# Reordered start-up of the first pair: second-half value projections, weight splitting and the third image's embedding

A Trainium2 kernel in raw Bass, reviewed for correctness before it was run.

## The reference

~~~python
import numpy as np
import jax
import jax.numpy as jnp
def _softmax(x, axis=-1):
    return jax.nn.softmax(x, axis=axis)
def _gelu(x):
    return jax.nn.gelu(x, approximate=True)
def _silu(x):
    return jax.nn.silu(x)
def _sigmoid(x):
    return jax.nn.sigmoid(x)
def _layernorm(x, axis=-1, eps=1e-05):
    m = jnp.mean(x, axis=axis, keepdims=True)
    v = jnp.var(x, axis=axis, keepdims=True)
    return (x - m) / jnp.sqrt(v + eps)
def _scatter_add(tgt, idx, src, axis=0):
    return tgt.at[idx].add(src)
def _segment_sum(src, seg, n):
    return jax.ops.segment_sum(src, seg, n)
kernel_name = 'mk_vit_tower_d1_tok_img1024_r4_4554fd'
def setup_inputs(seed: int=0):
    np.random.seed(seed)
    _w = jnp.asarray
    def _rec_inputs():
        import jax
        import jax.numpy as jnp
        _rk = jax.random.key(seed)
        x = -0.00011082 + 0.999858 * jax.random.normal(jax.random.fold_in(_rk, 1), (16, 5, 128, 128), jnp.float32)
        return x
    x = _rec_inputs()
    def _L0_tok_setup():
        import jax, jax.numpy as jnp
        import numpy as np
        PATCH = 8
        EPS = 1e-05
        def _patchify(x):
            B, C, H, Wd = x.shape
            p = PATCH
            x = x.reshape(B, C, H // p, p, Wd // p, p)
            x = x.transpose(0, 2, 4, 1, 3, 5)
            return x.reshape(B, H // p * (Wd // p), C * p * p)
        key = jax.random.key(seed)
        k1, k2 = jax.random.split(key)
        B, C, H, W_ = (32, 5, 128, 128)
        in_feat, embed_dim = (C * PATCH * PATCH, 256)
        x = jax.random.normal(k1, (B, C, H, W_), dtype=jnp.float32)
        W = jax.random.normal(k2, (in_feat, embed_dim), dtype=jnp.float32) * (1.0 / np.sqrt(in_feat))
        gamma = jnp.ones((embed_dim,), dtype=jnp.float32)
        return {'x': x, 'W': W, 'gamma': gamma}
    _L0_tok_all = _L0_tok_setup()
    _L0_tok_in = {k: v for k, v in _L0_tok_all.items() if k in ('W', 'gamma')}
    del _L0_tok_all
    def _L0_attn_setup():
        import jax, jax.numpy as jnp
        import numpy as np
        B, S, D_MODEL = (2, 512, 256)
        H, D = (16, 64)
        D_INNER = H * D
        EPS = 1e-05
        key = jax.random.key(seed)
        ks = jax.random.split(key, 10)
        sc = 0.02
        return {'x': jax.random.normal(ks[0], (B, S, D_MODEL), dtype=jnp.float32), 'Wq': jax.random.normal(ks[1], (D_MODEL, D_INNER), dtype=jnp.float32) * sc, 'Wk': jax.random.normal(ks[2], (D_MODEL, D_INNER), dtype=jnp.float32) * sc, 'Wv': jax.random.normal(ks[3], (D_MODEL, D_INNER), dtype=jnp.float32) * sc, 'Wg': jax.random.normal(ks[4], (D_MODEL, D_INNER), dtype=jnp.float32) * sc, 'Wa': jax.random.normal(ks[5], (D_MODEL, H), dtype=jnp.float32) * sc, 'ba': jax.random.normal(ks[6], (H,), dtype=jnp.float32) * sc, 'Wo': jax.random.normal(ks[7], (D_INNER, D_MODEL), dtype=jnp.float32) * sc, 'gn_w': jnp.ones((D_INNER,), dtype=jnp.float32), 'gn_b': jnp.zeros((D_INNER,), dtype=jnp.float32)}
    _L0_attn_all = _L0_attn_setup()
    _L0_attn_in = {k: v for k, v in _L0_attn_all.items() if k in ('Wq', 'Wk', 'Wv', 'Wg', 'Wa', 'ba', 'Wo', 'gn_w', 'gn_b')}
    del _L0_attn_all
    def _L0_ffn_setup():
        import jax, jax.numpy as jnp
        import numpy as np
        EMBED_DIM = 256
        HIDDEN_DIM = 1024
        NUM_EXPERTS = 8
        TOP_K = 2
        key = jax.random.key(seed)
        ks = jax.random.split(key, 4)
        std1 = float(np.sqrt(2.0 / EMBED_DIM))
        std2 = float(np.sqrt(2.0 / HIDDEN_DIM))
        x = jax.random.normal(ks[0], (1, 512, EMBED_DIM), dtype=jnp.float32)
        w_router = jax.random.normal(ks[1], (EMBED_DIM, NUM_EXPERTS), dtype=jnp.float32) * 0.02
        w1 = jax.random.normal(ks[2], (NUM_EXPERTS, EMBED_DIM, HIDDEN_DIM), dtype=jnp.float32) * std1
        b1 = jnp.zeros((NUM_EXPERTS, HIDDEN_DIM), dtype=jnp.float32)
        w2 = jax.random.normal(ks[3], (NUM_EXPERTS, HIDDEN_DIM, EMBED_DIM), dtype=jnp.float32) * std2
        b2 = jnp.zeros((NUM_EXPERTS, EMBED_DIM), dtype=jnp.float32)
        return {'x': x, 'w_router': w_router, 'w1': w1, 'b1': b1, 'w2': w2, 'b2': b2}
    _L0_ffn_all = _L0_ffn_setup()
    _L0_ffn_in = {k: v for k, v in _L0_ffn_all.items() if k in ('w_router', 'w1', 'b1', 'w2', 'b2')}
    del _L0_ffn_all
    return {'x': x, 'L0_tok_W': _L0_tok_in['W'], 'L0_tok_gamma': _L0_tok_in['gamma'], 'L0_attn_Wq': _L0_attn_in['Wq'], 'L0_attn_Wk': _L0_attn_in['Wk'], 'L0_attn_Wv': _L0_attn_in['Wv'], 'L0_attn_Wg': _L0_attn_in['Wg'], 'L0_attn_Wa': _L0_attn_in['Wa'], 'L0_attn_ba': _L0_attn_in['ba'], 'L0_attn_Wo': _L0_attn_in['Wo'], 'L0_attn_gn_w': _L0_attn_in['gn_w'], 'L0_attn_gn_b': _L0_attn_in['gn_b'], 'L0_ffn_w_router': _L0_ffn_in['w_router'], 'L0_ffn_w1': _L0_ffn_in['w1'], 'L0_ffn_b1': _L0_ffn_in['b1'], 'L0_ffn_w2': _L0_ffn_in['w2'], 'L0_ffn_b2': _L0_ffn_in['b2']}
def reference(x, L0_tok_W, L0_tok_gamma, L0_attn_Wq, L0_attn_Wk, L0_attn_Wv, L0_attn_Wg, L0_attn_Wa, L0_attn_ba, L0_attn_Wo, L0_attn_gn_w, L0_attn_gn_b, L0_ffn_w_router, L0_ffn_w1, L0_ffn_b1, L0_ffn_w2, L0_ffn_b2):
    import jax
    import jax.numpy as jnp
    def _L0_tok_ref(x, W, gamma):
        import jax, jax.numpy as jnp
        import numpy as np
        PATCH = 8
        EPS = 1e-05
        def _patchify(x):
            B, C, H, Wd = x.shape
            p = PATCH
            x = x.reshape(B, C, H // p, p, Wd // p, p)
            x = x.transpose(0, 2, 4, 1, 3, 5)
            return x.reshape(B, H // p * (Wd // p), C * p * p)
        tokens = _patchify(x)
        h = jnp.einsum('bnf,fd->bnd', tokens, W)
        mu = jnp.mean(h, axis=-1, keepdims=True)
        var = jnp.mean(jnp.square(h - mu), axis=-1, keepdims=True)
        out = (h - mu) * jax.lax.rsqrt(var + EPS) * gamma
        return out
    def _L0_attn_ref(x, Wq, Wk, Wv, Wg, Wa, ba, Wo, gn_w, gn_b):
        import jax, jax.numpy as jnp
        import numpy as np
        B, S, D_MODEL = (2, 512, 256)
        H, D = (16, 64)
        D_INNER = H * D
        EPS = 1e-05
        b, s, _ = x.shape
        q = jax.nn.silu(jnp.einsum('bsm,md->bsd', x, Wq).reshape(b, s, H, D).transpose(0, 2, 1, 3))
        k = jax.nn.silu(jnp.einsum('bsm,md->bsd', x, Wk).reshape(b, s, H, D).transpose(0, 2, 1, 3))
        v = jnp.einsum('bsm,md->bsd', x, Wv).reshape(b, s, H, D).transpose(0, 2, 1, 3)
        log_alpha = -jax.nn.softplus(jnp.einsum('bsm,mh->bsh', x, Wa) + ba)
        cum = jnp.cumsum(log_alpha, axis=1).transpose(0, 2, 1)
        diff = cum[:, :, :, None] - cum[:, :, None, :]
        causal = jnp.tril(jnp.ones((s, s), dtype=bool))
        decay = jnp.exp(jnp.where(causal, diff, -jnp.inf))
        attn = jnp.einsum('bhid,bhjd->bhij', q, k) * decay
        o = jnp.einsum('bhij,bhjd->bhid', attn, v)
        o = o.transpose(0, 2, 1, 3)
        mean = jnp.mean(o, axis=(1, 3), keepdims=True)
        var = jnp.var(o, axis=(1, 3), keepdims=True)
        o = (o - mean) / jnp.sqrt(var + EPS)
        o = o * gn_w.reshape(H, D) + gn_b.reshape(H, D)
        o = o.reshape(b, s, H * D)
        gate = jax.nn.sigmoid(jnp.einsum('bsm,md->bsd', x, Wg))
        return jnp.einsum('bsd,dm->bsm', o * gate, Wo)
    def _L0_ffn_ref(x, w_router, w1, b1, w2, b2):
        import jax, jax.numpy as jnp
        import numpy as np
        EMBED_DIM = 256
        HIDDEN_DIM = 1024
        NUM_EXPERTS = 8
        TOP_K = 2
        orig_shape = x.shape
        xf = x.reshape(-1, EMBED_DIM)
        logits = xf @ w_router
        probs = jax.nn.softmax(logits, axis=-1)
        topk_w, topk_idx = jax.lax.top_k(probs, TOP_K)
        mask = jax.nn.one_hot(topk_idx, NUM_EXPERTS, dtype=xf.dtype)
        weights = jnp.sum(topk_w[..., None] * mask, axis=1)
        h = jnp.einsum('te,ieh->tih', xf, w1) + b1
        h = jax.nn.gelu(h)
        out = jnp.einsum('tih,ihe->tie', h, w2) + b2
        out = jnp.sum(out * weights[..., None], axis=1)
        return out.reshape(orig_shape)
    h = _L0_tok_ref(x, L0_tok_W, L0_tok_gamma)
    h = h + _L0_attn_ref(_layernorm(h, axis=-1), L0_attn_Wq, L0_attn_Wk, L0_attn_Wv, L0_attn_Wg, L0_attn_Wa, L0_attn_ba, L0_attn_Wo, L0_attn_gn_w, L0_attn_gn_b)
    h = h + _L0_ffn_ref(_layernorm(h, axis=-1), L0_ffn_w_router, L0_ffn_w1, L0_ffn_b1, L0_ffn_w2, L0_ffn_b2)
    return h
_drawn_inputs = setup_inputs
def setup_inputs(seed=0):
    import zlib
    import numpy as np
    out = dict(_drawn_inputs(seed))
    spreads = {'L0_tok_gamma': (1.0, 0.2),
     'L0_attn_gn_w': (1.0, 0.2),
     'L0_attn_gn_b': (0.0, 0.1),
     'L0_ffn_b1': (0.0, 0.355),
     'L0_ffn_b2': (0.0, 0.363)}
    factors = {'L0_attn_ba': 4.91}
    for name, (base, spread) in spreads.items():
        noise = np.random.default_rng([zlib.crc32(name.encode()), seed]).standard_normal(out[name].shape)
        drawn = base * np.exp(spread * noise) if base else spread * noise
        out[name] = jnp.asarray(drawn.astype(out[name].dtype))
    for name, factor in factors.items():
        out[name] = (out[name] * factor).astype(out[name].dtype)
    return out
~~~

## The kernel before

This version passed the check below.

Parts that the change does not touch are left out, as marked.

~~~python
from collections import namedtuple
from contextlib import ExitStack
import numpy as np
import concourse.bass as bass
from concourse import mybir
F32 = mybir.dt.float32
F32R = mybir.dt.float32r
I32 = mybir.dt.int32
U32 = mybir.dt.uint32
ALU = mybir.AluOpType
ACT = mybir.ActivationFunctionType
AX = mybir.AxisListType
P = 128
B = 16
S = 256
NS = S // P
C, PATCH, SIDE = 5, 8, 128
FEAT = C * PATCH * PATCH
KT = FEAT // P
KREM = FEAT - KT * P
E = 256
EC = E // P
H, D = 16, 64
DI = H * D
NP = DI // P
X = 8
HID = 1024
HC = HID // P
TOPK = 2
T = B * S
NPR = B // 2
TP = 2 * NS
GC = NP // 2
RING = 5
EPS = 1e-5
BLK = 256
BS = BLK // P
CAP = T + BLK
NBLK = -(-T // BLK)
NGEL = 4
WQ = 4
YB = (BS + 1) // 2
HB = 4
NF = 4
N1 = 10
NU = 9
N2 = (T * TOPK // P + X - 1 - NU) // 2 - N1
NB = N1 + N2 - NF
NL = NB - NU
NT = N1 + N2 + NU
UB = T // BLK
Blk = namedtuple("Blk", "j par n b r r1 w1n w2n")
NUM, WT, EX = E, E + 1, E + 3
EW = E + 5
LW = S + P
SP2 = 2 * S
def vit_layer(nc, xT, w_tok, gamma, wq, wk, wv, wg, wa, ba, wo, gn_w, gn_b,
# ... lines 58 to 60 left out
    with ExitStack() as ctx:
        def sb(name, shape, dt=F32):
            return ctx.enter_context(nc.sbuf_tensor(name, shape, dt))
        def sem(name):
            return ctx.enter_context(nc.semaphore(name))
        h_d = nc.dram_tensor("h_scratch", (B, P, NS * E), F32).ap()
        cum_d = nc.dram_tensor("cum_scratch", (NPR, 2, H, LW), F32).ap()
        lists_d = nc.dram_tensor("expert_rows", (X * CAP + BLK, EW), F32).ap()
# ... lines 69 to 83 left out
        with nc.sbuf_tensor("big_w", [P, 20480], F32) as big_w:
# ... lines 85 to 102 left out
        with nc.sbuf_tensor("xt_lo", [P, KT + 1, S], F32R) as xt_lo:
            pass
        xt = sb("xt", [P, KT + 1, S])
        with nc.sbuf_tensor("wt_lo", [P, KT + 1, E], F32R) as wt_lo:
# ... lines 107 to 109 left out
        with nc.sbuf_tensor("big_lo", [P, 8192], F32R) as big_lo:
# ... lines 111 to 165 left out
        def embed_bank(n):
            return {1: 1, 2: 7}.get(n, 6)
        gst = sb("gst", [P, NP, 2, 3])
        gm = sb("gm", [P, GC, 2])
# ... lines 170 to 250 left out
        bank = [ctx.enter_context(nc.psum_tensor(f"bank{i}", [P, 512], F32)) for i in range(8)]
# ... lines 252 to 256 left out
        dec_in0 dec_in1 dec_in2 dec_in3 dec_in4 causal exp_done
        v_ps v_done q_ps k_ps g_ps tq_done tk_done tg_done sq_done sk_done s_ps mult_done o_ps o_done gst_done
        gn1_ps gn_step gt2_done gn2_ps gv_done gr_done yn_done gate_done yh_done yl_done
        wo_ps hb_in h2a_done h2_done h2_out b_st b_ve b_rs b_xn x2_ps x2_done lg_ps lg_done top_done topi_done ntop_done
# ... lines 261 to 266 left out
        M = {n: sem(n) for n in names}
# ... lines 268 to 286 left out
        LAST = NF + NL
# ... lines 288 to 298 left out
        ROUNDS = NU // 2
        SCAT = 16 * NS * TOPK
        EARLY = 5
        SPAN = range(-2, NPR)
        W_ATT = [wq, wv, wk, wg, wo]
        w_parts = [wsp[0], wsp[2], wsp[1], wsp[3], wo_sp]
        PIECES = [(0, 0), (1, 0), (2, 0), (3, 0), (0, 1), (1, 1), (2, 1), (3, 1), (4, 0)]
# ... lines 306 to 668 left out
        def _(act):
# ... lines 670 to 726 left out
            def tanh_g(p, c):
# ... lines 728 to 730 left out
                have(act, "gate_done", 4 * (p - 1) + c // 2 + 1)
                act.activation(tg[:, c, :], bank[2][:, :], ACT.Tanh, scale=0.5).then_inc(M["tg_done"], 1)
            def keep_v(p, i, source):
                t, n = i % TP, i // TP
                act.wait_ge(M["v_ps"], 2 * TP * p + i + 1)
                have(act, "o_ps", 2 * NP * (p - 1) + (2 * GC if n == 0 else 2 * NP))
                if p == 0 and t >= NS and n == 0:
                    act.wait_ge(M["tok_ps"], 2)
                act.activation(v_sb[:, t, n * 512:(n + 1) * 512], bank[source][:, :], ACT.Copy).then_inc(M["v_done"], 1)
            def decay(p, c, u):
                n = 2 * NP * p + 2 * c + u
# ... lines 742 to 810 left out
                active(whole(j), c, gel_u[c], BLK)
            def active_one(k, c):
                act.wait_ge(M["y_ps"], k.j - 1)
                active(k, c, gel_1[c], P)
            def activated(k, c):
                if not isinstance(k.b, int) or HC * k.b + c - NGEL + 1 > 0:
                    act.wait_ge(M["gl_done"], HC * k.b + max(c - NGEL + 1, 0))
                active(k, c, gel[c % NGEL], BLK)
            def hidden_hi(k, c):
                act.wait_ge(M["gel_done"], HC * k.j + c + 1)
                act.wait_ge(M["y_half" if c < HC // 2 else "y_ps"], k.j)
                act.activation(g_sp[0][:, c, :], gel[c % NGEL], ACT.Copy).then_inc(M["gh_done"], 1)
            def last_step(p):
                nxt = pair(p + 1)
                keep_o(p, 6)
                if pair(p + 2) or not nxt:
                    y_hi(p, 0, 0)
                if nxt:
                    tanh_g(p + 1, 0)
                    if not pair(p + 2):
                        y_hi(p, 0, 0)
                    y_hi(p, 0, 1)
                    tanh_q(p + 1, 0)
                    keep_v(p + 1, 0, 2)
                    tanh_k(p + 1, 0)
                    keep_v(p + 1, 1, 2)
                    decay(p + 1, 0, 0)
                    decay(p + 1, 0, 1)
                else:
                    x_early(0)
                    keep_o(p, 7)
                    y_hi(p, 0, 1)
                    active_early(0, 0)
            def step(p, c):
                nxt, post, routed = pair(p + 1), pair(p - 1), pair(p - 2)
                if c == 7:
                    last_step(p)
                    return
                if c > 0:
                    keep_o(p, c - 1)
                elif post:
                    keep_o(p - 1, 7)
                if c == 4 and nxt:
                    keep_xnT(2 * p + 3)
                if c == 6 and post:
                    keep_x2(2 * p - 2)
                if c == 5 and nxt:
                    softplus(p + 1)
                if c == 1 and nxt:
                    patches_hi(2 * p + 3)
                late = c in (1, 3, 5) or (p, c) == (0, 0)
                if not late:
                    decay(p, c + 1, 0)
                tanh_g(p, c + 1)
                if c == 4 and pair(p + 2):
                    patches_hi(2 * p + 4)
                if c in (1, 2) and post:
                    affined(p - 1, 1, c - 1)
                if c == 6:
                    affined(p, 0, 0)
                tanh_q(p, c + 1)
                if c == 0 and p > 0:
                    keep_v(p, 2, 2)
                if c in (1, 2, 3):
                    keep_v(p, {1: 4, 2: 6, 3: 7}[c], 2)
                if c == 3 and post:
                    y_hi(p - 1, 1, 1)
                tanh_k(p, c + 1)
                if p == 0 and c < 3:
                    weight_hi(*((2, 1), (3, 1), (4, 0))[c])
                if c == 0 and p > 0:
                    keep_v(p, 3, 2)
                if c == 1:
                    keep_v(p, 5, 2)
                if c == 6 and nxt:
                    keep_cum(p + 1)
                    xn_hi(p + 1)
                if c == 6 and post:
                    keep_x2(2 * p - 1)
                if c == 1 and nxt:
                    keep_xnT(2 * p + 2)
                if late:
                    decay(p, c + 1, 0)
                decay(p, c + 1, 1)
                if c == 0 and routed:
                    top_exp(2 * p - 4)
                    top_exp(2 * p - 3)
                if c == 2 and post:
                    y_hi(p - 1, 1, 0)
                if c == 3 and nxt:
                    scaled_h(2 * p + 3)
                if c == 6:
                    affined(p, 0, 1)
                if c == 1 and nxt:
                    scaled_h(2 * p + 2)
            weight_hi(0, 0)
            weight_hi(1, 0)
            keep_xnT(0)
            keep_xnT(1)
            xn_hi(0)
            weight_hi(2, 0)
            softplus(0)
            tanh_q(0, 0)
            keep_v(0, 0, 2)
            keep_cum(0)
            weight_hi(3, 0)
            keep_v(0, 1, 3)
            scaled_h(0)
            keep_v(0, 2, 4)
            keep_v(0, 3, 5)
            scaled_h(1)
            tanh_k(0, 0)
            weight_hi(0, 1)
            tanh_g(0, 0)
            weight_hi(1, 1)
            token_weights_hi()
            decay(0, 0, 0)
            decay(0, 0, 1)
            for p in range(NPR):
                for c in range(NP):
                    step(p, c)
            for c in range(1, 5):
                active_early(0, c)
            active_early(0, 5)
            affined(NPR - 1, 1, 0)
            active_early(0, 6)
            affined(NPR - 1, 1, 1)
            active_early(0, 7)
            x_early(1)
            y_hi(NPR - 1, 1, 0)
            y_hi(NPR - 1, 1, 1)
            top_exp(2 * NPR - 4)
            top_exp(2 * NPR - 3)
            for c in range(HC // 2):
                active_early(1, c)
            keep_x2(2 * NPR - 2)
# ... lines 947 to 1016 left out
        def _(pe):
# ... lines 1018 to 1046 left out
                                               start=(s == 0 and k == 0 and j == 0), stop=(k == KT and j == 1), skip_group_check=True)
                mm.then_inc(M["tok_ps"], 1)
            def turn(n):
                pe.wait_ge(M["s1_u"], NS * (n + 1))
                pe.wait_ge(M["s1_xn"], NS * (n + 1))
                for k in range(EC):
                    for s in range(NS):
                        mm = pe.transpose(bank[1 if n == 1 else 6][:, k * S + s * P:k * S + (s + 1) * P], of(n, side_n)[:, s, k * P:(k + 1) * P], ident[:, :])
                mm.then_inc(M["s1_tps"], 1)
            def logits(p):
                pe.wait_ge(M["s1_xnT"], 2 * (p + 1))
                for t in range(TP):
                    for k in range(EC):
                        mm = pe.matmul(bank[6][:, t * H:(t + 1) * H], xs[:, k, t * P:(t + 1) * P], wa_sb[:, k, :],
                                       start=(k == 0), stop=(k == EC - 1))
                mm.then_inc(M["s1_aps"], 1)
            def cum(p):
                have(pe, "x2_done", 2 * p - 3)
                pe.wait_ge(M["sp_la"], p + 1)
                pe.matmul(bank[6][:, 0:TP * H], upper[:, :], la[:, :, :].rearrange("p t n -> p (t n)"), start=True, stop=False,
                          skip_group_check=True)
                pe.matmul(bank[6][:, 0:TP * H].rearrange("p (u s n) -> p u s n", u=2, s=NS)[:, :, 1, :], ones[:, :],
                          la[:, 0:TP:NS, :], start=False, stop=True, skip_group_check=True).then_inc(M["cum_ps"], 1)
            def cum_rows(p):
                pe.wait_ge(M["ncum_done"], 2 * (p + 1))
                pe.transpose(bank[6][0:TP * H, 0:P], ccs[:, :], ident[:, :]).then_inc(M["ct_ps"], 1)
            def values(p, i, target, free, count):
                t, n = i % TP, i // TP
                if p == 0 and i in (0, TP):
                    pe.wait_ge(M["ws_lo"], weight_done(1, i // TP))
                pe.wait_ge(M["xl_done"], p + 1)
                have(pe, free, count)
                for k in range(EC):
                    for j, (wp, xp) in enumerate(three(wsp[2], xn_sp)):
                        mm = pe.matmul(bank[target][:, :], xp[:, k, t * P:(t + 1) * P], wp[:, k, n * 512:(n + 1) * 512],
                                       start=(k == 0 and j == 0), stop=(k == EC - 1 and j == 2))
                mm.then_inc(M["v_ps"], 1)
            def project(target, w, c, m):
                for k in range(EC):
                    for j, (wp, xp) in enumerate(three(wsp[w], xn_sp)):
                        mm = pe.matmul(bank[target][:, :], wp[:, k, c * P:(c + 1) * P], xp[:, k, :],
                                       start=(k == 0 and j == 0), stop=(k == EC - 1 and j == 2))
                mm.then_inc(M[m], 1)
            def queries(p, c):
                if p == 0 and c in (0, NP // 2):
                    pe.wait_ge(M["ws_lo"], weight_done(0, c // (NP // 2)))
                pe.wait_ge(M["xl_done"], p + 1)
                have(pe, "sq_done", NP * p + c)
                if (p, c) != (0, 1):
                    have(pe, "mult_done", 4 * (NP * p + c - 1) + 3)
                project(0, 0, c, "q_ps")
            def keys(p, c):
                if p == 0 and c in (0, NP // 2):
                    pe.wait_ge(M["ws_lo"], weight_done(2, c // (NP // 2)))
                have(pe, "sk_done", NP * p + c)
                if (p, c) != (0, 1):
                    have(pe, "mult_done", 4 * (NP * p + c - 1) + 4)
                project(1, 1, c, "k_ps")
            def gates(p, c):
                if p == 0 and c in (0, NP // 2):
                    pe.wait_ge(M["ws_lo"], weight_done(3, c // (NP // 2)))
                pe.wait_ge(M["xl_done"], p + 1)
                have(pe, "tg_done", NP * p + c)
                have(pe, "v_done", 2 * TP * p + {0: 0 if p > 0 else 1, 1: 2, 2: 4, 3: 6, 4: 7, 5: 8}.get(c, 0))
                have(pe, "h2a_done", 2 * p if c == 1 else 0)
                project(2, 3, c, "g_ps")
            def scores(p, c, u):
                n = 4 * (NP * p + c) + 2 * u
                pe.wait_ge(M["sq_done"], NP * p + c + 1)
                pe.wait_ge(M["sk_done"], NP * p + c + 1)
                if u == 0:
                    have(pe, "mult_done", n)
                if n == 0:
                    pe.wait_ge(M["v_done"], TP)
                    pe.wait_ge(M["ct_copied"], 1)
                q, k = (x[c % 2][:, u * S:(u + 1) * S] for x in (q_s, k_s))
                for hh in range(2):
                    r = slice(D * hh, D * hh + D)
                    pe.matmul(score_bank(p, c, u, hh)[:, 0:S], k[r, 0:P], q[r, :], start=True, stop=True)
                for hh in range(2):
                    r = slice(D * hh, D * hh + D)
                    pe.matmul(score_bank(p, c, u, hh)[:, S:LW], k[r, P:S], q[r, P:S], start=True, stop=True).then_inc(M["s_ps"], 1)
            def weighted(p, c, u):
                n = 4 * (NP * p + c) + 2 * u
                a = dec[n // 2 % RING]
                if u == 0:
                    have(pe, "o_done", NP * p + c)
                    if n == 0:
                        pe.wait_ge(M["mult_done"], 4)
                pe.wait_ge(M["v_done"], 2 * TP * p + (0 if c < GC else TP) + NS * (u + 1))
                for hh in range(2):
                    h = 2 * c + hh
                    pe.wait_ge(M["mult_done"], n + hh + 1)
                    pe.matmul(bank[3][D * hh:D * hh + D, u * S:(u + 1) * S], v_sb[:, NS * u, h * D:(h + 1) * D], a[:, hh, 0:S],
                              start=True, stop=False)
                for hh in range(2):
                    h = 2 * c + hh
                    mm = pe.matmul(bank[3][D * hh:D * hh + D, u * S + P:(u + 1) * S], v_sb[:, NS * u + 1, h * D:(h + 1) * D], a[:, hh, S:LW],
                                   start=False, stop=True)
                mm.then_inc(M["o_ps"], 1)
            def gn_mean(p, g, free, count):
                n = 2 * p + g
                have(pe, free, count)
                pe.wait_ge(M["gst_done"], GC * (n + 1))
                pe.matmul(bank[7][:, 0:2 * GC], half[:, :], gst[:, GC * g:GC * g + GC, :, 1], start=True, stop=True).then_inc(M["gn1_ps"], 1)
            def gn_var(p, g):
                n = 2 * p + g
                pe.wait_ge(M["gt2_done"], n + 1)
                pe.matmul(bank[7][:, 0:2 * GC], half[:, :], gt[:, :, :].rearrange("p c u -> p (c u)"), start=True, stop=True).then_inc(M["gn2_ps"], 1)
            def out_proj(p, g, u, target, free, count):
                if p == 0 and g == 0 and u == 0:
                    pe.wait_ge(M["ws_lo"], weight_done(4, 0))
                have(pe, free, count)
                pe.wait_ge(M["yl_done"], 4 * p + 2 * g + 2)
                for j in range(GC):
                    for s in range(NS):
                        for q, (wp, yp) in enumerate(three(wo_sp, (y_hi_sp, olo[:, GC * g:GC * g + GC, :]))):
                            mm = pe.matmul(bank[target][:, s * E:(s + 1) * E], yp[:, j, u * S + s * P:u * S + (s + 1) * P], wp[:, GC * g + j, :],
                                           start=(j == 0 and s == 0 and q == 0), stop=(j == GC - 1 and q == 2),
                                           skip_group_check=True)
                mm.then_inc(M["wo_ps"], 1)
            def turn2(n, free, count, target=7):
                u = n % 2
                have(pe, free, count)
                pe.wait_ge(M["b_xn"], NS * (n + 1))
                for k in range(EC):
                    for s in range(NS):
# ... lines 1174 to 1211 left out
            def early1(j, c):
                if j == 0:
                    if c == 0:
                        pe.wait_ge(M["tg_done"], NP * NPR)
                    if c == 1:
                        pe.wait_ge(M["mult_done"], 2 * H * NPR)
# ... lines 1218 to 1226 left out
                                   start=(i == 0), stop=(i == EC - 1))
                mm.then_inc(M["hid_ps"], 1)
            def early2(j, c):
                if c == 0:
                    if j == 0:
                        pe.wait_ge(M["h2a_done"], 2 * NPR - 1)
                    have(pe, "y_done", YB * j)
                pe.wait_ge(M["gel_done"], HC * j + c + 1)
                w = wf[j][1].rearrange("p (k n) -> p k n", k=HC)
                for s in range(BS):
                    mm = pe.matmul(bank[6][:, s * E:(s + 1) * E], gel_u[c][:, s * P:(s + 1) * P], w[:, c, :],
                                   start=(c == 0 and s == 0), stop=(c == HC - 1), skip_group_check=True)
                if c == HC // 2 - 1:
                    mm.then_inc(M["y_half"], 1)
                if c == HC - 1:
                    mm.then_inc(M["y_ps"], 1)
            def last_step(p):
                main, nxt = pair(p), pair(p + 1)
                scores(p, 7, 0)
                scores(p, 7, 1)
                if pair(p + 2):
                    tokens(2 * p + 4)
                if pair(p - 1):
                    route(2 * p - 1)
                if p == NPR - 1:
                    turn_first()
                if nxt:
                    gates(p + 1, 0)
                    queries(p + 1, 0)
                    values(p + 1, 0, 2, "tg_done", NP * (p + 1) + 1)
                    keys(p + 1, 0)
                    values(p + 1, 1, 2, "v_done", 2 * TP * (p + 1) + 1)
                    out_proj(p, 0, 0, 7, "lg_done", 2 * p)
                    out_proj(p, 0, 1, 2, "v_done", 2 * TP * (p + 1) + 2)
                weighted(p, 7, 0)
                weighted(p, 7, 1)
                if p == NPR - 1:
                    early1(0, 0)
            def step(p, c):
                nxt, post, routed = pair(p + 1), pair(p - 1), pair(p - 2)
                if c == 7:
                    last_step(p)
                    return
                scores(p, c, 0)
                scores(p, c, 1)
                if c == 2 and nxt:
                    tokens(2 * p + 3)
                gates(p, c + 1)
                if c == 1 and routed:
                    ranks(p - 2, *(("gv_done", 2 * p) if post else ("taken_done", p - 2)))
                if c == 4 and post:
                    out_proj(p - 1, 1, 0, 7, *(("taken_done", p - 1) if routed else ("gv_done", 2 * p)))
                if c == 5:
                    gn_mean(p, 0, "h2_done", 2 * p)
                if c == 6 and nxt:
                    cum(p + 1)
                if c == 6 and post:
                    route(2 * p - 2)
                queries(p, c + 1)
                if c == 0 and post:
                    gn_mean(p - 1, 1, "h2a_done", 2 * p - 1)
                if c == 0 and p > 0:
                    values(p, 2, 2, "tg_done", NP * p + 2)
                if c == 1:
                    values(p, 4, 2, "tg_done", NP * p + 3)
                if c == 2:
                    values(p, 6, 2, "tg_done", NP * p + 4)
                if c == 3:
                    values(p, 7, 2, "tg_done", NP * p + 5)
                if c == 4 and nxt:
                    logits(p + 1)
                if c == 6 and nxt:
                    cum_rows(p + 1)
                keys(p, c + 1)
                if c == 0 and post:
                    gn_var(p - 1, 1)
                if c == 0 and p > 0:
                    values(p, 3, 2, "v_done", 2 * TP * p + 3)
                if c == 1:
                    values(p, 5, 2, "v_done", 2 * TP * p + 5)
                if c == 1 and nxt:
                    turn(2 * p + 2)
                if c == 3 and nxt:
                    turn(2 * p + 3)
                if c == 4 and post:
                    out_proj(p - 1, 1, 1, 7, "h2_done", 2 * p - 1)
                if c == 5:
                    gn_var(p, 0)
                if c == 5 and post:
                    turn2(2 * p - 2, "s1_z", 2 * min(p + 2, NPR) - 1, 6)
                if c == 6 and post:
                    turn2(2 * p - 1, "lg_done", 2 * p - 1)
                weighted(p, c, 0)
                weighted(p, c, 1)
            tokens(0)
            tokens(1)
            pe.wait_ge(M["c_in"], 64)
            pe.wait_ge(M["c_sum"], 32)
            keep_running(2)
            tokens(2)
            keep_running(2)
            turn(0)
            turn(1)
            keep_running(2)
            logits(0)
            queries(0, 0)
            values(0, 0, 2, "s1_xnT", 2)
            cum(0)
            values(0, 1, 3, "s1_xnT", 2)
            cum_rows(0)
            values(0, 2, 4, "s1_xnT", 2)
            values(0, 3, 5, "s1_xnT", 2)
            keys(0, 0)
            gates(0, 0)
            pe.wait_ge(M["g_in"], 16 * 7)
            for p in range(NPR):
                for c in range(NP):
                    step(p, c)
            early1(0, 1)
            early1(0, 2)
            early1(0, 3)
            gn_mean(NPR - 1, 1, "lg_done", 2 * NPR - 2)
            early1(0, 4)
            gn_var(NPR - 1, 1)
            early1(0, 5)
            out_proj(NPR - 1, 0, 0, 6, "s1_xnT", B)
            early1(0, 6)
            out_proj(NPR - 1, 0, 1, 7, "gv_done", 2 * NPR)
            early1(0, 7)
            turn_early(1)
            early2(0, 0)
            early2(0, 1)
            ranks(NPR - 2, "h2a_done", 2 * NPR)
            early2(0, 2)
            early2(0, 3)
            early1(1, 0)
            early1(1, 1)
            out_proj(NPR - 1, 1, 0, 7, "taken_done", NPR - 1)
            early1(1, 2)
            early1(1, 3)
            out_proj(NPR - 1, 1, 1, 7, "h2_done", 2 * NPR - 1)
            for c in range(4, HC):
# ... lines 1369 to 1496 left out
        def _(dve):
            def embed(n):
                dve.wait_ge(M["tok_ps"], n + 1)
                have(dve, "h_out", 16 * n if n > 1 else 0)
# ... lines 1501 to 1554 left out
            def xn_lo(p):
                dve.wait_ge(M["xh_done"], p + 1)
                dve.tensor_tensor(xn_sp[1][:, :, :].rearrange("p k n -> p (k n)"), xs[:, :, :].rearrange("p k n -> p (k n)"),
                                  f32(xn_sp[0][:, :, :].rearrange("p k n -> p (k n)")), ALU.subtract).then_inc(M["xl_done"], 1)
            def weight_lo(i, h):
                dve.wait_ge(M["ws_hi"], weight_done(i, h))
                hi, lo = (piece(i, h, part.rearrange("p k n -> p (k n)")) for part in w_parts[i])
# ... lines 1562 to 1611 left out
            def gated(p, g, j):
                cs = slice(GC * g + 2 * j, GC * g + 2 * j + 2)
                dve.wait_ge(M["yn_done"], 4 * GC * p + 2 * GC * g + 4 * (j + 1))
                dve.wait_ge(M["tg_done"], NP * p + GC * g + 2 * j + 2)
                dve.scalar_tensor_tensor(out=osb[:, cs, :], in0=tg[:, cs, :], scalar=1.0, in1=osb[:, cs, :],
                                         op0=ALU.add, op1=ALU.mult).then_inc(M["gate_done"], 1)
# ... lines 1618 to 1845 left out
                    silu_q(p + 1, 0)
                    y_lo(p, 0, 1)
                    silu_k(p + 1, 0)
                    first_half(p, 0)
                    first_half(p, 1)
                    if post:
                        choose(2 * p - 2)
                else:
                    head_stats(p, 7)
                    y_lo(p, 0, 1)
            def step(p, c):
                nxt, post, routed = pair(p + 1), pair(p - 1), pair(p - 2)
                if c == 7:
                    last_step(p)
                    return
                if c == 5 and post:
                    residual(2 * p - 1)
                decayed(p, c, 0)
                decayed(p, c, 1)
                if c == 1 and post:
                    affine_steps(p - 1, 1)
                if c == 6:
                    affine_steps(p, 0)
                if c > 0:
                    head_stats(p, c - 1)
                elif post:
                    head_stats(p - 1, 7)
                    spread(p - 1, 1)
                if c == 3 and post:
                    gated(p - 1, 1, 1)
                if c == 5:
                    spread(p, 0)
                    if post:
                        normed(2 * p - 2)
                if c == 6 and nxt:
                    running_sums(p + 1)
                if c == 6 and post:
                    normed(2 * p - 1)
                    keep_logits(2 * p - 2)
                if c == 1 and nxt and p > 0:
                    patches_lo(2 * p + 3)
                if c == 2 and nxt:
                    embed(2 * p + 3)
                if c == 4 and post:
                    residual(2 * p - 2)
                silu_q(p, c + 1)
                if (p, c) == (0, 2):
                    weight_lo(3, 1)
                if c == 4 and pair(p + 2):
                    patches_lo(2 * p + 4)
                if c == 0 and routed:
                    choose(2 * p - 3)
                if c == 1 and nxt:
                    embed_norm(2 * p + 2)
                if c == 2 and routed:
                    place(p - 2, 0)
                if c == 3 and nxt:
                    embed_norm(2 * p + 3)
                if c == 3 and p == NPR - 1:
                    first_tables()
                if (p, c) == (0, 1):
                    token_weights_lo()
                silu_k(p, c + 1)
                if (p, c) == (0, 0):
                    weight_lo(1, 1)
                if (p, c) == (0, 1):
                    patches_lo(3)
                    weight_lo(2, 1)
                if c == 0:
                    if post:
                        affine(2 * p - 1)
                    if nxt and p > 0:
                        embed(2 * p + 2)
                    if p == NPR - 1:
                        first_counts()
                if c == 1:
                    if post:
                        gated(p - 1, 1, 0)
                    if routed:
                        keep_ranks(p - 2)
                        weigh(p - 2)
                if c == 2 and routed:
                    place(p - 2, 1)
                if c == 3 and post:
                    y_lo(p - 1, 1, 0)
                    y_lo(p - 1, 1, 1)
                if c == 4:
                    if nxt:
                        decay_logits(p + 1)
                    else:
                        first_places()
                if c == 5:
                    affine(2 * p)
                    if nxt:
                        log_decay(p + 1)
                if c == 6:
                    gated(p, 0, 0)
            dve.memset(dec[0][:, 0, :], 0.0).then_inc(M["zeroed"], 1)
            dve.memset(taken[:, :], 0.0).then_inc(M["gnh"], 1)
            dve.wait_ge(M["c_in"], 64)
            embed(0)
            embed(1)
            embed_norm(0)
            embed_norm(1)
            weight_lo(0, 0)
            weight_lo(1, 0)
            xn_lo(0)
            decay_logits(0)
            weight_lo(2, 0)
            log_decay(0)
            running_sums(0)
            silu_q(0, 0)
            weight_lo(3, 0)
            silu_k(0, 0)
            weight_lo(0, 1)
            embed(2)
            dve.wait_ge(M["g_in"], 16 * 7)
            dve.tensor_scalar(gnwh[:, :], gnw[:, :], 0.5, None, ALU.mult).then_inc(M["gnh"], 1)
            dve.tensor_scalar(gnbh[:, :], gnb[:, :], 0.5, None, ALU.mult).then_inc(M["gnh"], 1)
            dve.wait_ge(M["gnh"], 3)
            for p in range(NPR):
                for c in range(NP):
                    step(p, c)
                    if p == 0 and c == 2:
                        weight_lo(4, 0)
            p = NPR - 1
            spread(p, 1)
            affine(2 * p + 1)
            choose(2 * p - 2)
            affine_steps(p, 1)
            choose(2 * p - 1)
            first_half(p, 0)
            gated(p, 1, 0)
            first_half(p, 1)
            gated(p, 1, 1)
            y_lo(p, 1, 0)
            keep_ranks(p - 1)
            y_lo(p, 1, 1)
            weigh(p - 1)
            place(p - 1, 0)
            place(p - 1, 1)
            row_tails(whole(0), rows_u[0], BS)
            residual(2 * p)
            residual(2 * p + 1)
            normed(2 * p)
            normed(2 * p + 1)
            keep_y(whole(0), BS)
            keep_logits(2 * p)
            choose(2 * p)
            keep_logits(2 * p + 1)
            choose(2 * p + 1)
            weigh(p)
            row_tails(whole(1), rows_u[1], BS)
            keep_ranks(p)
            place(p, 0)
            place(p, 1)
            keep_y(whole(1), BS)
            last_tables()
            row_tails(whole(2), rows_u[0], BS)
            keep_y(whole(2), BS)
            row_tails(whole(3), rows_u[1], BS)
            for q in range(WQ):
                w_lo("w1", w1_sp[0], w1_f[0], 0, q)
            x_lo(whole(NF), 0)
            for q in range(WQ):
                w_lo("w2", w2_sp[0], w2_f[0], 0, q)
            def whole_row(k, b_par, before, nxt):
                for c in range(HC):
                    hidden_lo(k, c)
                    if c < WQ:
                        w_lo("w1", w1_sp[1 - b_par], w1_f[nxt.par], k.b + 1, c)
                    if c >= HC - WQ:
                        w_lo("w2", w2_sp[1 - b_par], w2_f[nxt.par], k.b + 1, c - (HC - WQ))
                    if c == 2:
                        keep_y(before, BS)
                    if c == 3:
                        x_lo(nxt, 1 - b_par)
                    if c == 4:
                        row_tails(k, rows_f[k.par], BS)
# ... lines 2025 to 2066 left out
_INS = ['x', 'L0_tok_W', 'L0_tok_gamma', 'L0_attn_Wq', 'L0_attn_Wk', 'L0_attn_Wv', 'L0_attn_Wg', 'L0_attn_Wa',
        'L0_attn_ba', 'L0_attn_Wo', 'L0_attn_gn_w', 'L0_attn_gn_b', 'L0_ffn_w_router', 'L0_ffn_w1', 'L0_ffn_b1',
        'L0_ffn_w2', 'L0_ffn_b2']
def constants():
# ... lines 2071 to 2076 left out
    return {
# ... lines 2078 to 2082 left out
        "c_iota": np.tile(n.astype(np.float32), (P, 1)),
        "c_first": np.concatenate([np.tile((np.arange(N1) + 1) * BLK, X), (n[None, :] <= n[:, None]).reshape(-1),
                                   np.repeat(np.arange(N1), X)]).astype(np.float32).reshape(1, -1),
        "c_then": np.concatenate([np.tile(np.arange(UB) * BLK + P, X), (n[None, :] <= n[:, None]).reshape(-1),
# ... lines 2087 to 2098 left out
def kernel(**inputs):
# ... lines 2100 to 2103 left out
    for name, a in {**laid_out(inputs), **constants()}.items():
        arrays[f"in_{name}"] = a
        args.append(nc.dram_tensor(f"in_{name}", a.shape, mybir.dt.from_np(a.dtype), kind="ExternalInput").ap())
    out = nc.dram_tensor("out_0", (B, S, E), F32, kind="ExternalOutput").ap()
# ... lines 2108 to 2111 left out
~~~

## The change

For the first pair of images, the value projections of token tiles 0 and 1 for the upper heads (indices 4 and 5) move from step (0, 1) to step (0, 0), right after the keys, on both TensorE and ScalarE. To have the weights ready, VectorE splits the second half of `wv` before the main loop. The embedding of image 2 leaves the prologue and takes the slot that later pairs already use, so VectorE no longer waits early for the first `h` stores. The wait in `gates(0, 2)` rises to match the new use of bank 2.

~~~diff
--- before.py
+++ after.py
@@ -870,18 +870,21 @@
                     affined(p, 0, 0)
                 tanh_q(p, c + 1)
                 if c == 0 and p > 0:
                     keep_v(p, 2, 2)
-                if c in (1, 2, 3):
+                if c in (1, 2, 3) and (p, c) != (0, 1):
                     keep_v(p, {1: 4, 2: 6, 3: 7}[c], 2)
                 if c == 3 and post:
                     y_hi(p - 1, 1, 1)
                 tanh_k(p, c + 1)
                 if p == 0 and c < 3:
                     weight_hi(*((2, 1), (3, 1), (4, 0))[c])
                 if c == 0 and p > 0:
                     keep_v(p, 3, 2)
-                if c == 1:
+                if (p, c) == (0, 0):
+                    keep_v(p, 4, 2)
+                    keep_v(p, 5, 2)
+                if c == 1 and p > 0:
                     keep_v(p, 5, 2)
                 if c == 6 and nxt:
                     keep_cum(p + 1)
                     xn_hi(p + 1)
@@ -1106,9 +1109,9 @@
                 if p == 0 and c in (0, NP // 2):
                     pe.wait_ge(M["ws_lo"], weight_done(3, c // (NP // 2)))
                 pe.wait_ge(M["xl_done"], p + 1)
                 have(pe, "tg_done", NP * p + c)
-                have(pe, "v_done", 2 * TP * p + {0: 0 if p > 0 else 1, 1: 2, 2: 4, 3: 6, 4: 7, 5: 8}.get(c, 0))
+                have(pe, "v_done", 2 * TP * p + {0: 0 if p > 0 else 1, 1: 2, 2: 4 if p > 0 else 6, 3: 6, 4: 7, 5: 8}.get(c, 0))
                 have(pe, "h2a_done", 2 * p if c == 1 else 0)
                 project(2, 3, c, "g_ps")
             def scores(p, c, u):
                 n = 4 * (NP * p + c) + 2 * u
@@ -1286,9 +1289,9 @@
                 if c == 0 and post:
                     gn_mean(p - 1, 1, "h2a_done", 2 * p - 1)
                 if c == 0 and p > 0:
                     values(p, 2, 2, "tg_done", NP * p + 2)
-                if c == 1:
+                if c == 1 and p > 0:
                     values(p, 4, 2, "tg_done", NP * p + 3)
                 if c == 2:
                     values(p, 6, 2, "tg_done", NP * p + 4)
                 if c == 3:
@@ -1297,13 +1300,16 @@
                     logits(p + 1)
                 if c == 6 and nxt:
                     cum_rows(p + 1)
                 keys(p, c + 1)
+                if (p, c) == (0, 0):
+                    values(p, 4, 2, "tg_done", 2)
+                    values(p, 5, 2, "v_done", 5)
                 if c == 0 and post:
                     gn_var(p - 1, 1)
                 if c == 0 and p > 0:
                     values(p, 3, 2, "v_done", 2 * TP * p + 3)
-                if c == 1:
+                if c == 1 and p > 0:
                     values(p, 5, 2, "v_done", 2 * TP * p + 5)
                 if c == 1 and nxt:
                     turn(2 * p + 2)
                 if c == 3 and nxt:
@@ -1905,17 +1911,15 @@
                     first_tables()
                 if (p, c) == (0, 1):
                     token_weights_lo()
                 silu_k(p, c + 1)
-                if (p, c) == (0, 0):
-                    weight_lo(1, 1)
                 if (p, c) == (0, 1):
                     patches_lo(3)
                     weight_lo(2, 1)
                 if c == 0:
                     if post:
                         affine(2 * p - 1)
-                    if nxt and p > 0:
+                    if nxt:
                         embed(2 * p + 2)
                     if p == NPR - 1:
                         first_counts()
                 if c == 1:
@@ -1957,9 +1961,9 @@
             silu_q(0, 0)
             weight_lo(3, 0)
             silu_k(0, 0)
             weight_lo(0, 1)
-            embed(2)
+            weight_lo(1, 1)
             dve.wait_ge(M["g_in"], 16 * 7)
             dve.tensor_scalar(gnwh[:, :], gnw[:, :], 0.5, None, ALU.mult).then_inc(M["gnh"], 1)
             dve.tensor_scalar(gnbh[:, :], gnb[:, :], 0.5, None, ALU.mult).then_inc(M["gnh"], 1)
             dve.wait_ge(M["gnh"], 3)
~~~

## The check

The check is the build for the chip, then a run in the instruction-level simulator with its race detector on. The run must end, and the outputs must be finite and agree with the reference within bounds. The ways it can end:

A. it passes
B. a data race: two accesses to the same memory (SBUF, PSUM or DRAM) that nothing orders, a PSUM bank conflict among them
C. a semaphore race: a wait that different increments can meet, or an increment or clear that is not ordered with a wait and can change what the wait sees
D. deadlock or hang: instructions wait on each other for ever, whether the build finds the cycle, the simulator stops, or the run times out
E. NaN or inf turns up in an output or on the way
F. wrong values: finite, but they differ from the reference by more than the check allows
G. a read of memory that was never written or still holds another tile's data, or an access out of bounds
H. the build refuses the kernel: no space, an operand or instruction that the hardware rules do not allow, or a check of the builder such as low-precision accumulation
I. the chip stops the program with an error

## The review, before the run

**Bank 2, the most exposed resource.** Before `last_step`, TensorE writes it in `gates` and `values`; ScalarE reads it in `tanh_g` and `keep_v`. The new order on TensorE for p = 0 is:
- `gates(0,1)` waits `tg_done` 1 and `v_done` 2.
- `values(0,4)` waits `tg_done` 2, so `tanh_g(0,1)` has read the bank.
- `values(0,5)` waits `v_done` 5, so `keep_v(0,4)` has read it.
- `gates(0,2)` now waits `2: 4 if p > 0 else 6`, so `keep_v(0,5)` has read it. The old value 4 would have been a race; it was changed.
- `gates(0,3)` still waits 6. `values(0,6)` waits `tg_done` 4, `gates(0,4)` waits 7, `values(0,7)` waits `tg_done` 5 and `gates(0,5)` waits 8.

For p > 0 every guard keeps its old branch.

**Counts of `v_ps` and `v_done`.** For p = 0, both engines run indices 0–3 in the prologue, 4 and 5 in step (0,0), 6 in (0,2) and 7 in (0,3). The exclusion `(p, c) != (0, 1)` and the guards `c == 1 and p > 0` remove the old copies, so each index runs once. `keep_v` waits for 5 and then 6. `weighted` for c >= GC needs `v_done` 6 and 8, reached as before.

**Weight split.** `PIECES` puts (1,1) sixth. VectorE still runs (0,0), (1,0), (2,0), (3,0), (0,1), (1,1), (2,1), so `ws_lo` numbering holds. `values(0,4)` has i == TP and waits `weight_done(1, 1)`. `weight_lo(1,1)` needs ScalarE's `weight_hi(1,1)`, which follows `tanh_g(0,0)`. That needs `gates(0,0)`, which needs `ws_lo` 4 and `v_done` 1. VectorE's part of this is already issued, so there is no cycle.

**Cycle check in step (0,0).**
- ScalarE runs `tanh_g`, `tanh_q`, `tanh_k`, `weight_hi(2,1)`, `keep_v` 4 and 5, then the decays of c = 1.
- TensorE runs scores, gates, queries, keys, `values` 4 and 5, then `weighted(0,0,*)`.
- `weighted` needs `mult_done` 4. The exponentials behind it were issued in ScalarE's prologue, so they do not sit behind the new `keep_v` calls.

**`embed(2)`.** It reads bank 7 (`embed_bank(2)` is 7), written by `tokens(2)` under `tok_ps` 3. The next visible writer of bank 7 is `gn_mean(0,0)` at c == 5. That waits `gst_done` 4, and VectorE signals it in `head_stats(0,3)`, after `embed(2)`.

Step (0,0) scores cannot be in bank 7. `scores` at n == 0 waits `v_done` 4 and `ct_copied`, which fits banks 3–6, and nothing there waited for `embed(2)` in the passing version either.

`turn(2)` waits `s1_u` and `s1_xn` 6. `embed_norm(2)` is still at (0,1), after `embed(2)`. `token_weights_lo` and `patches_lo(3)` also still follow it. Its `h_out` 32 needs `scaled_h(0)` and `scaled_h(1)`, and a third store cannot occur before it, so no other increment can meet the wait.

**`v_sb`.** Indices 4 and 5 write `v_sb[:, 0:2, 512:1024]`, which no c < GC `weighted` reads. `have(act, "o_ps", ...)` evaluates to 0 for p = 0, n = 1. The only visible early alias concerns t >= NS and is guarded by `tok_ps` 2, already passed in indices 2 and 3.

**Numerics and shapes.** Same operations on the same operands. Moved calls have unchanged shapes, and `start`/`stop` flags are untouched.

**Least trusted place.** The omitted GpSimd and sync streams. If one of them consumed `embed(2)`'s signal before the causal or decay work of step (0,0), VectorE would now wait for ever. The visible consumer, `turn(2)`, also needs `embed_norm(2)`, which did not move. Later pairs already embed in this slot, so such an order is unlikely. A hidden SBUF alias under the moved writes is the second doubt.

A 0.86, B 0.05, C 0.01, D 0.05, E 0.005, F 0.015, G 0.005, H 0.005, I 0.00

Forecast: A

## The result

The version passed the check. It also gave the right result on a Trainium2 chip.

## An earlier try

An earlier version of this change failed with a data race:

~~~text
PsumBankConflict: PSUM bank conflict (core 0): PE WRITE(bank2) and the earlier Activation READ(bank2) both use PSUM bank 2, partitions 0-31, and nothing orders them: the earlier instruction is Activation instruction #46 and engine PE is only synchronized with Activation instructions through #45. Two engines may not access one 2048-byte PSUM bank within the same 32-partition quadrant at the same time, reads included and whether or not their bytes overlap (here partitions 0-127 on Activation and 0-127 on PE): the bank is one single-ported RAM per partition and the hardware does not arbitrate. On trn2 the NEFF runs to completion and NRT reports TRAINIUM_NC_ERROR_TYPE_PSUM_COLLISION (NRT_EXEC_COMPLETED_WITH_ERR, code 1004), a colliding read can return corrupted data and a colliding Activation or DVE write is mostly dropped; measured for every pairing of a PE write, an Activation read or write and a DVE read or write in one block, clean across quadrants and across banks. Order the two with a semaphore wait, or put them on different banks. (neuron-cc's scheduler fences such pairs, in a pass concourse does not run; Tile serializes the accesses to each PSUM bank.)
[cut]
~~~

From that version to this one:

~~~diff
--- before.py
+++ after.py
@@ -1104,19 +1104,19 @@
                 have(pe, "sk_done", NP * p + c)
                 if (p, c) != (0, 1):
                     have(pe, "mult_done", 4 * (NP * p + c - 1) + 4)
                 project(1, 1, c, "k_ps")
             def gates(p, c):
                 if p == 0 and c in (0, NP // 2):
                     pe.wait_ge(M["ws_lo"], weight_done(3, c // (NP // 2)))
                 pe.wait_ge(M["xl_done"], p + 1)
                 have(pe, "tg_done", NP * p + c)
-                have(pe, "v_done", 2 * TP * p + {0: 0 if p > 0 else 1, 1: 2, 2: 4, 3: 6, 4: 7, 5: 8}.get(c, 0))
+                have(pe, "v_done", 2 * TP * p + {0: 0 if p > 0 else 1, 1: 2, 2: 4 if p > 0 else 6, 3: 6, 4: 7, 5: 8}.get(c, 0))
                 have(pe, "h2a_done", 2 * p if c == 1 else 0)
                 project(2, 3, c, "g_ps")
             def scores(p, c, u):
                 n = 4 * (NP * p + c) + 2 * u
                 pe.wait_ge(M["sq_done"], NP * p + c + 1)
                 pe.wait_ge(M["sk_done"], NP * p + c + 1)
                 if u == 0:
                     have(pe, "mult_done", n)
                 if n == 0:
~~~

## Which parts matter

Each of these was run through the same check:

- the change without its part at lines 874 to 874 (from `if c in (1, 2, 3):`) of the kernel before: failed with a data race ("PsumBankConflict: PSUM bank conflict (core 0): Activation READ(bank2) and the earlier PE WRITE(bank2) both use PSUM bank 2, partitions 0-31, and nothing orders them: the earlier instruction is PE instruction #444 and engine Activation is only synchronized with PE instructions through #432. Two engines may not access one 2048-byte PSUM bank within the same 32-partition quadrant at the same time, reads included and whether or not their bytes overlap (here partitions 0-127 on PE and 0-127 on Activation): the bank is one single-ported RAM per partition and t")
- the change without its part at lines 883 to 1110 (from `if c == 1:`) of the kernel before: deadlocked ("DeadlockException: Deadlock detected! / simulate(): machine quiescent with 32 timeline(s) still parked — deadlock: /   core 0 I-14788: parked on SemWait { wait: SyncWait { sync_type: semaphore, id: 166, ant_name: Some("s_ps"), wait_mode: sem_ge_imm, wait_value: Some(5), wait_reg: None }, receive_overhead_ns: 7 }")
- the change without its part at lines 1290 to 1290 (from `if c == 1:`) of the kernel before: failed with a data race ("PsumBankConflict: PSUM bank conflict (core 0): PE WRITE(bank2) and the earlier Activation READ(bank2) both use PSUM bank 2, partitions 0-31, and nothing orders them: the earlier instruction is Activation instruction #79 and engine PE is only synchronized with Activation instructions through #77. Two engines may not access one 2048-byte PSUM bank within the same 32-partition quadrant at the same time, reads included and whether or not their bytes overlap (here partitions 0-127 on Activation and 0-127 on PE): the bank is one single-ported RAM per partition")

## Why

**Bank 2 after the moved value projections.** Before `last_step`, whose `out_proj` also writes it, TensorE writes this bank in `gates` and `values`, and ScalarE reads it in `tanh_g` and `keep_v`. For p = 0 the chain is as follows:
- `values(p, 4, 2, "tg_done", 2)` waits until `tanh_g(0,1)` has read the bank.
- `values(p, 5, 2, "v_done", 5)` waits until `keep_v(0,4)` has read it.
- `gates(0,2)` now waits for `2: 4 if p > 0 else 6`, so `keep_v(0,5)` has read it.

The earlier try decides the last item. It differed only in keeping 4 there. TensorE already knew of `v_done` 5 from `values(0,5)`, so a wait for 4 added nothing, and `keep_v(0,5)` stayed uncovered. The report has TensorE one ScalarE instruction short ("#46" against "#45"). That fits `keep_v(0,5)` directly behind `keep_v(0,4)`. The other waits of `gates(0,2)` do not help, because `tg_done` 2 comes from a `tanh_g` issued before both `keep_v` calls.

**One `keep_v` per index.** `(p, c) != (0, 1)` drops the old evacuation of index 4. Without it the run reports a bank 2 conflict. A repeat would leave `v_done` at 9 after pair 0 instead of 8. In `last_step(0)`, `values(1,1)` waits for exactly 9, so it could write bank 2 before `keep_v(1,0)` had read it.

The reported gap fits this. ScalarE knows TensorE through #432, `keys` issues 2 × 3 = 6 matmuls, `values(1,1)` issues 6 more, and the conflict is at #444. The absolute number is not counted out here, since prologue code is left out.

**One `values` per index.** `c == 1 and p > 0` drops the old projection of index 4. Without it the run reports a bank 2 conflict. A repeat puts `v_ps` one ahead, so `keep_v(0,6)` could pass its wait for 7 before `values(0,6)` had written. The reported gap (#79 against #77) fits `tanh_g`, `tanh_q`, `keep_v` in that order. The body of `tanh_q` is left out, and `keep_v(0,7)` would show the same gap.

**Producer and consumer moved together.** The run without lines 883 to 1110 leaves ScalarE without the two new `keep_v` calls and puts the wait of `gates(0,2)` back to 4, and it deadlocked before TensorE reached that wait. In code order, TensorE reaches `values(0,5)` in step (0,0), ahead of `scores(0,1)` and `gates(0,2)`. ScalarE's next `v_done` increment is `keep_v(0,5)` in step (0,1), behind `tanh_g(0,2)`. TensorE waits for `v_done` 5, which stands at 4. ScalarE waits in `keep_o(0,0)`, at the start of step (0,1), for `weighted(0,0,*)`, which TensorE has not reached. The printed waiter on `s_ps` 5 fits: step (0,0) gives four increments, and the fifth needs `scores(0,1)`.

**Weights.** `values(0,4)` waits `weight_done(1, 1)`. VectorE now splits that piece in the prologue, and the order in `PIECES` is unchanged. On ScalarE `weight_hi(1,1)` stands behind `tanh_g(0,0)`, which needs `gates(0,0)`; the visible VectorE inputs of that call come earlier. The body of `weight_hi` is left out.

**`embed(2)` and bank 7.** The next visible writer is `gn_mean(0,0)`. It waits `gst_done` 4, reached by `head_stats(0,3)` in step (0,4), behind `embed(2)`.

**Not settled.** The VectorE moves were never reverted alone (not run), nor were the guards on index 5 (not run). The definition of `score_bank` is left out. That it avoids bank 7 while `embed(2)` is pending rests on the passing run.

## On a chip

The version also gave the right result on a Trainium2 chip. The Trainium skill's PSUM page says the hardware does not arbitrate bank collisions, and that reads near the edge of the overlap can be wrong without an error. So one good chip run would not prove the bank 2 waits; the waits in the code, with the race detector's pass, carry that.

## The review in hindsight

The forecast was right. The deciding step was the bank 2 list: it put `values(0,5)` ahead of `gates(0,2)` and concluded "The old value 4 would have been a race; it was changed." The earlier try failed with a bank 2 race when only that value was left at 4. The check that "each index runs once" covers the two other bank 2 races, and the cycle check of step (0,0) lists on ScalarE the two `keep_v` calls whose absence gave the deadlock.

One argument stops short. On bank 7 the review wrote, of the scores of step (0,0), that "nothing there waited for `embed(2)` in the passing version either". For `scores(0,0)` that agrees with the visible waits. The review did not look at `scores(0,1)`, which step (0,1) issues, and the same could not be said of it. In the kernel before the change that call waits `sq_done` 2, and `silu_q(0,1)` stands behind `embed(2)` on VectorE, so the wait did order them. After the change `silu_k(0,1)` precedes `embed(2)`, and that order is gone. The two VectorE listings show this. Safety then rests on which banks `score_bank` picks, which is left out above; the run passed.

## What to carry to other kernels

When a buffer's users are moved, list its writes and reads in the new order and recompute the threshold of each wait between them, the first write after the moved users included; here the wait of a call that had not moved had to rise from 4 to 6. Remove each moved call from its old place on every engine, because a leftover repeat puts a counting semaphore one ahead and weakens later waits. Move a producer and the consumer that frees its bank together, or the next producer can wait for an increment that lies behind its own later work.
